# A change to a kernel

A Trainium2 kernel in raw Bass. Each change is traced through the code before it is run; then its result is given, and at the end why.

## The inputs

The reference program's inputs, by name, type and shape:

~~~text
x: float32 [3125, 128]
src: int32 [53125]
dst: int32 [53125]
edge_attr_128: float32 [53125, 128]
L0_gnn_W_fs: float32 [128, 64]
L0_gnn_b_fs: float32 [64]
L0_gnn_W_gn: float32 [128, 128]
L0_gnn_b_gn: float32 [128]
L0_gnn_W_gin: float32 [64, 128]
L0_gnn_b_gin: float32 [128]
L1_gnn_u: float32 [16, 128]
L1_gnn_W1: float32 [128, 512]
L1_gnn_b1: float32 [128]
L1_gnn_W2: float32 [128, 384]
L1_gnn_b2: float32 [128]
~~~

## The kernel

This version passes the check below. Parts that the changes do not touch are left out, as marked.

~~~python
import concourse.bass as bass
from concourse import mybir
from contextlib import ExitStack
N_NODES, N_EDGES, F, FE = 3125, 53125, 128, 64
P = 128
NT = -(-N_NODES // P)
NPAD = NT * P
TG = 4
GROUPS = [range(t, min(t + TG, NT)) for t in range(0, NT, TG)]
NG = len(GROUPS)
AHEAD = 2
CH = 512
TPC = CH // P
RING = 4
RING2 = 8
NCH = -(-N_EDGES // (CH * RING2)) * RING2
EPAD = NCH * CH
HALF = EPAD // 2
NCH1 = NCH // 2
EC = EPAD // P
TPG = TPC - 1
NSPLIT = 3
HC = EC // NCH1
EPS = 1e-5
DST_PAD = NPAD
MID = 2048
SKIP = 1 << 17
def gnn_program(nc, x, src1, src_hot, src2, dst, edge_t, w_fs, b_fs, w_gn, b_gn, w_gin, b_gin, u, w1_t, b1,
                w2_t, b2, out):
    fp32, bf16, i32, u8 = mybir.dt.float32, mybir.dt.bfloat16, mybir.dt.int32, mybir.dt.uint8
    fp16 = mybir.dt.float16
    ALU = mybir.AluOpType
    ACT = mybir.ActivationFunctionType
    with ExitStack() as ctx:
        def sb(name, shape, dt=fp32):
            return ctx.enter_context(nc.sbuf_tensor(name, shape, dt))
        def sem(name):
            return ctx.enter_context(nc.semaphore(name))
        def sems(name, n):
            return [sem(f"{name}{i}") for i in range(n)]
        p_tab = nc.dram_tensor("p_tab", (NPAD, FE), fp32).ap()
        b_tab = nc.dram_tensor("b_tab", (NPAD, F), fp32).ap()
        same_dram = nc.dram_tensor("same_dram", (1, EPAD), u8).ap()
        max_rows = nc.dram_tensor("max_rows", (HALF, 2 * FE), fp32).ap()
        seed_rows = nc.dram_tensor("seed_rows", (EPAD, F), fp32).ap()
        sum_rows = nc.dram_tensor("sum_rows", (EPAD, F), fp32).ap()
# ... lines 47 to 53 left out
        ident_bf = sb("ident_bf", [P, P], bf16)
        ident_h = sb("ident_h", [P, P], fp16)
# ... lines 56 to 71 left out
        stats = sb("stats", [P, NT, 6])
        mv = sb("mv", [P, NT, 2])
        std = sb("std", [P, NT])
        rstd = sb("rstd", [P, NT])
        shift = sb("shift", [P, NT])
        h = sb("h", [P, 2, TG, F])
        agg2_t = sb("agg2_t", [P, 2, TG, P])
        res = sb("res", [P, 2, TG, F])
        p_out = sb("p_out", [P, NT, FE])
        agg1 = p_out
        carry = sb("carry", [P, FE])
        carried = ht[:, :, 0:FE]
        agg1_t = sb("agg1_t", [FE, 2, TG, P])
        place = sb("place", [P, HALF], u8)
        same1 = place[:, :]
        ab = place[:, 0:4 * NT * 2 * F].bitcast(fp32).rearrange("p (t c) -> p t c", t=NT)
        agg2 = ab
        dst_hi = sb("dst_hi", [P, EC], bf16)
        dst_lo = sb("dst_lo", [P, EC], bf16)
        same_row = sb("same_row", [P, EC], u8)
        same2 = sb("same2", [P, EPAD], u8)
        sizes = [2 * NT * NSPLIT * FE, 2 * NT * P, 2 * 2 * NT * 2 * P, 4 * NT * FE]
        ends = [sum(sizes[:n + 1]) for n in range(len(sizes))]
        parts, node_wide, hot_src, rest = (same2[:, e - n:e].bitcast(dt)
                                           for e, n, dt in zip(ends, sizes, (bf16, fp16, bf16, fp32)))
        parts = parts.rearrange("p (t c) -> p t c", t=NT)
        node_wide = node_wide.rearrange("p (t e) -> p t e", t=NT)
        hot_src = hot_src.rearrange("p (k t h e) -> p k t h e", k=2, t=NT, h=2)
        rest = rest.rearrange("p (t f) -> p t f", t=NT)
        src_i = sb("src_i", [P, NCH1, 2], i32)
        src_m = sb("src_m", [P, 2, 2], fp16)
        row_parts = sb("row_parts", [P, 2, NSPLIT, 2, FE], bf16)
        hot_lo = sb("hot_lo", [P, 2, HC, P], bf16)
        hot_hi = sb("hot_hi", [P, 2, HC, NT], bf16)
        count = sb("count", [NT, P])
        upto = sb("upto", [NT, P])
        end_row = sb("end_row", [NT, P])
        before = sb("before", [NT, 1])
        seg_end = sb("seg_end", [P, NT])
# ... lines 111 to 133 left out
        ps = [ctx.enter_context(nc.psum_tensor(f"ps{i}", [P, 2 * CH], fp32)) for i in range(4)]
        bank = [ps[i // 2][:, (i % 2) * CH:(i % 2 + 1) * CH] for i in range(8)]
        hist = bank[4][0:NT, 0:P]
        seg_ps = bank[4][:, P:P + 2 * NT]
        before_ps = bank[4][0:NT, 2 * P:2 * P + 1]
        bias_ps = bank[5][:, 0:2 * F]
        row_ps = bank[5][:, 0:2 * NSPLIT * FE]
        src_ps = [bank[6 + k][:, 0:P].bitcast(fp16).rearrange("p (h e) -> p h e", h=2) for k in range(2)]
        x_loaded = sems("x_loaded", NG)
        w0_loaded = sem("w0_loaded")
        w12_loaded = sem("w12_loaded")
        dst_loaded = sem("dst_loaded")
        mid_loaded = sem("mid_loaded")
# ... lines 147 to 159 left out
        b_made = sem("b_made")
        a_ready = sem("a_ready")
        b_ready = sem("b_ready")
# ... lines 163 to 180 left out
        src_loaded = sem("src_loaded")
# ... lines 182 to 184 left out
        parts_ready = sem("parts_ready")
        staged = sem("staged")
        spread = sem("spread")
        hot_src_ready = sem("hot_src_ready")
        row_made = sem("row_made")
        row_split = sem("row_split")
        zeroed = sem("zeroed")
        pick1_loaded = sems("pick1_loaded", RING)
        got1 = sems("got1_", RING)
        turn = sem("turn")
        rows_t = sem("rows_t")
        hot_ready = sem("hot_ready")
        hist_added = sem("hist_added")
# ... lines 198 to 214 left out
        b_stored = sem("b_stored")
        seeded = sem("seeded")
        pick2_loaded = sems("pick2_loaded", RING2)
        got2 = sems("got2_", RING2)
# ... lines 219 to 222 left out
        summed = sem("summed")
# ... lines 224 to 233 left out
        out_prod = sem("out_prod")
        out_pre = sem("out_pre")
        out_ready = sem("out_ready")
        out_stored = sem("out_stored")
        max_rows_half = max_rows.rearrange("r (h f) -> (r h) f", h=2)
        block = ctx.enter_context(nc.Block())
        @block.sync
        def _(sp):
            x_v = x.rearrange("(t p) f -> p t f", p=P)
            def load_row(to, row, done):
                sp.dma_start(to, row.unsqueeze(0).to_broadcast([P, to.shape[-1]])).then_inc(done, 16)
            for q, g in enumerate(GROUPS):
                sp.dma_start(xs[:, g.start:g.stop, :], x_v[:, g.start:g.stop, :]).then_inc(x_loaded[q], 16)
# ... lines 247 to 249 left out
                    sp.dma_start(dst_before[:, :], dst[:, 0:EPAD].rearrange("o (p c) -> (o p) c", p=P)
                                 ).then_inc(dst_loaded, 16)
                if q == 1:
                    sp.dma_start(w0[:, 0:FE], w_fs).then_inc(w0_loaded, 16)
                    load_row(bias_p[:, :], b_fs, w0_loaded)
                    sp.dma_start(w0[:, FE:], w_gn).then_inc(w0_loaded, 16)
            sp.dma_start(src_i[:, :, :].rearrange("p g h -> p (g h)"), src_hot).then_inc(src_loaded, 16)
            seed_blocks = seed_rows.rearrange("(g p r) f -> g p (r f)", p=P, r=2 * TPC)
            def feed1(i, k):
                g = RING * i + k
                if not isinstance(i, int):
                    sp.wait_ge(got1[k], 16 * 2 * TPG * i)
                sp.dma_start(pick[:, k, 0:2 * TPG], src1[bass.ds(g, 1), :, :].rearrange("o p c -> (o p) c")
                             ).then_inc(pick1_loaded[k], 16)
            def zero1(i, k):
                g = RING * i + k
                sp.dma_start(seed_blocks[bass.ds(g, 1), :, :].rearrange("o p c -> (o p) c"), zeros[:, :]
                             ).then_inc(zeroed, 16)
# ... lines 268 to 277 left out
            for q, g in enumerate(GROUPS):
                sp.wait_ge(p_relued, q + 1)
                sp.dma_start(p_v[:, g.start:g.stop, :], p_out[:, g.start:g.stop, :]).then_inc(p_stored, 16)
            sp.dma_start(mid_i[:, :], dst[0:1, HALF:HALF + 1].to_broadcast([P, 1])).then_inc(mid_loaded, 16)
            load_row(bias_g2[:, 0, :], b_gn, w12_loaded)
            load_row(bias_g2[:, 1, :], b_gin, w12_loaded)
            load_row(bias_12[:, 0, :], b1, w12_loaded)
            load_row(bias_12[:, 1, :], b2, w12_loaded)
            sp.dma_start(wgin[:, :], w_gin).then_inc(w12_loaded, 16)
            sp.dma_start(w1[:, :, :], w1_t.rearrange("(b p) f -> p b f", p=P)).then_inc(w12_loaded, 16)
            sp.dma_start(w2[:, :, :], w2_t.rearrange("(b p) f -> p b f", p=P)).then_inc(w12_loaded, 16)
            sp.dma_start(u0[:, :], u[0:1, :].rearrange("o f -> f o"), allow_slow_non_contiguous=True).then_inc(w12_loaded, 16)
            sp.wait_ge(consts, 1)
            for k in range(RING):
# ... lines 292 to 296 left out
            for k in range(RING):
                sp.wait_ge(stored1[k], 16 * (NCH1 // RING))
            sp.dma_start(carry[:, :], max_rows[HALF - 1:HALF, 0:FE].to_broadcast([P, FE])).then_inc(carry_loaded, 16)
            b_v = b_tab.rearrange("(t p) f -> p t f", p=P)
            sp.wait_ge(row_made, NCH1)
            piece = EPAD // NG // P * P
            for q, g in enumerate(GROUPS):
                e0, e1 = q * piece, (q + 1) * piece if q + 1 < NG else EPAD
                sp.wait_ge(agg1_got[q], 16 * len(g))
                sp.dma_start(same2[:, e0:e1], same_dram[0:1, e0:e1].to_broadcast([P, e1 - e0])).then_inc(same2_loaded, 16)
                sp.wait_ge(b_ready, q + 1)
                sp.dma_start(b_v[:, g.start:g.stop, :], ab[:, g.start:g.stop, F:2 * F]).then_inc(b_stored, 16)
            seed_chunks = seed_rows.rearrange("(c p r) f -> c p (r f)", p=P, r=TPC)
            def feed2(i, k):
                c, k4 = RING2 * i + k, k % RING
                if not isinstance(i, int):
                    sp.wait_ge(got2[k], 16 * TPC * i)
                elif k < RING:
                    sp.wait_ge(got1[k], 16 * 2 * TPG * (NCH1 // RING))
                sp.dma_start(pick[:, k, 0:TPC], src2[bass.ds(c, 1), :, :].rearrange("o p c -> (o p) c")
                             ).then_inc(pick2_loaded[k], 16)
                if not isinstance(i, int) or k >= RING:
                    sp.wait_ge(summed, c - RING + 1)
                sp.dma_start(edges[:, k4, :], edge_t[bass.ds(c, 1), :, :].rearrange("o p c -> (o p) c")
                             ).then_inc(edges_loaded[k4], 16)
                if isinstance(i, int) and k == 0:
                    sp.wait_ge(seeded, 16 * NT)
                sp.dma_start(seeds[:, k4, :, :].rearrange("p r f -> p (r f)"),
                             seed_chunks[bass.ds(c, 1), :, :].rearrange("o p c -> (o p) c")
                             ).then_inc(seeds_loaded[k4], 16)
            for k in range(RING2):
                feed2(0, k)
# ... lines 329 to 338 left out
            sp.dma_start(out[N_NODES - left:, :], xs[0:left, NT - 1, :]).then_inc(out_stored, 16)
            sp.wait_ge(out_stored, 16 * (sum(g.start < N_NODES // P for g in GROUPS) + 1))
        @block.gpsimd
        def _(pool):
# ... lines 343 to 382 left out
            for k in range(RING):
                pool.wait_ge(stored1[k], 16 * (NCH1 // RING))
            for t in range(NT):
                nc.gpsimd.indirect_dma_start(
                    out=agg1[:, t, :], out_offset=None, in_=max_rows_half[:, :],
                    in_offset=bass.IndirectOffsetOnAxis(ap=max_at[:, t:t + 1], axis=0),
                ).then_inc(agg1_got[t // TG], 16)
            pool.wait_ge(zeroed, 16 * NCH1)
            for t in range(NT):
                pool.wait_ge(a_ready, t // TG + 1)
                nc.gpsimd.indirect_dma_start(
                    out=seed_rows[:, :], out_offset=bass.IndirectOffsetOnAxis(ap=seed_at[:, t:t + 1], axis=0),
                    in_=ab[:, t, 0:F], in_offset=None, bounds_check=EPAD - 1, oob_is_err=False,
                ).then_inc(seeded, 16)
            pool.wait_ge(b_stored, 16 * NG)
            pool.wait_ge(rows_t, NCH1)
            def gather2(i, k):
                c = RING2 * i + k
                pool.wait_ge(pick2_loaded[k], 16 * i + 16)
                if not isinstance(i, int):
                    pool.wait_ge(summed, c - RING2 + 1)
                pool.sem_inc(turn, 1)
                for j in range(TPC):
                    nc.gpsimd.indirect_dma_start(
                        out=rows[:, k, j, :], out_offset=None, in_=b_tab[:, :],
                        in_offset=bass.IndirectOffsetOnAxis(ap=pick[:, k, j:j + 1], axis=0),
                    ).then_inc(got2[k], 16)
            for k in range(RING2):
                gather2(0, k)
# ... lines 412 to 414 left out
            for k in range(RING):
                pool.wait_ge(stored2[k], 16 * (NCH // RING))
            pool.wait_ge(b_stored, 16 * NG)
            for t in range(NT):
                nc.gpsimd.indirect_dma_start(
                    out=agg2[:, t, 0:F], out_offset=None, in_=sum_rows[:, :],
                    in_offset=bass.IndirectOffsetOnAxis(ap=last_at[:, t:t + 1], axis=0),
                ).then_inc(agg2_got[t // TG], 16)
        @block.scalar
        def _(act):
            def norm_std(q, phase):
                n, g = phase * NG + q, GROUPS[q]
                act.wait_ge(var_done, n + 1)
                nc.scalar.activation(std[:, g.start:g.stop], mv[:, g.start:g.stop, 1], ACT.Sqrt,
                                     bias=eps[:, 0:1]).then_inc(std_done, 1)
            def relu_ht(q, phase):
                n, g = phase * NG + q, GROUPS[q]
                act.wait_ge(ht_made, n + 1)
                nc.scalar.activation(ht[:, g.start:g.stop, :].rearrange("p t f -> p (t f)"),
                                     bank[n % 2][:, 0:len(g) * P], ACT.Relu).then_inc(ht_ready, 1)
            act.wait_ge(dve_consts, 1)
            nc.scalar.activation(std[:, 0:1], eps[:, 0:1], ACT.Sqrt).then_inc(act_warm, 1)
            act.wait_ge(act_warm, 1)
            for q in range(AHEAD):
                norm_std(q, 0)
# ... lines 440 to 451 left out
            def store1(i, k):
                g = RING * i + k
                act.wait_ge(back1, g + 1)
                if not (isinstance(i, int) and i == 0):
                    act.wait_ge(stored1[k], 16 * i)
                nc.scalar.copy(back[:, k, :], bank[2 + k % 2]).then_inc(copied1, 1)
                act.wait_ge(copied1, g + 1)
                act.dma_start(max_chunks[bass.ds(g, 1), :, :].rearrange("o p c -> (o p) c"), back[:, k, :]
                              ).then_inc(stored1[k], 16)
            def split_row(i, k):
                g = RING * i + k
                act.wait_ge(row_made, g + 1)
                if not (isinstance(i, int) and g < 2):
                    act.wait_ge(rows_t, g - 1)
                nc.scalar.copy(row_parts[:, k % 2, :, :, :],
                               row_ps.rearrange("p (h s f) -> p s h f", h=2, s=NSPLIT)).then_inc(row_split, 1)
# ... lines 468 to 479 left out
            def copy_agg1(q):
                m = len(GROUPS[q])
                act.wait_ge(agg1_turned, q + 1)
                if q >= 2:
                    act.wait_ge(gin_done, q - 1)
                nc.scalar.copy(agg1_t[:, q % 2, 0:m, :].rearrange("p t f -> p (t f)"), bank[2][0:FE, 0:m * P]
                               ).then_inc(agg1_t_ready, 1)
# ... lines 487 to 489 left out
            for q, g in enumerate(GROUPS):
                relu_ht(q, 1)
                if q + AHEAD < NG:
                    copy_agg1(q + AHEAD)
                act.wait_ge(b_made, q + 1)
                nc.scalar.copy(ab[:, g.start:g.stop, F:2 * F],
                               bank[6][:, 0:len(g) * F].rearrange("p (t f) -> p t f", f=F)).then_inc(b_ready, 1)
                if q + AHEAD < NG:
                    norm_std(q + AHEAD, 1)
            sum_chunks = sum_rows.rearrange("(c p r) f -> c p (r f)", p=P, r=TPC)
            def relu2(i, k):
                c = RING2 * i + k
                act.wait_ge(pre_ready, c + 1)
                nc.scalar.activation(msg[:, k % 2, :], msg[:, k % 2, :], ACT.Relu).then_inc(relued, 1)
            def store2(i, k):
                c, k4 = RING2 * i + k, k % RING
                act.wait_ge(back2, c + 1)
                if not isinstance(i, int) or c >= RING:
                    act.wait_ge(stored2[k4], 32 * i + 16 * (k // RING))
                nc.scalar.copy(back[:, k4, :], bank[4 + k % 2]).then_inc(copied2, 1)
                act.wait_ge(copied2, c + 1)
                act.dma_start(sum_chunks[bass.ds(c, 1), :, :].rearrange("o p c -> (o p) c"), back[:, k4, :]
                              ).then_inc(stored2[k4], 16)
            for k in range(RING2):
                relu2(0, k)
                if k > 0:
                    store2(0, k - 1)
            with act.Fori(1, NCH // RING2) as i:
                for k in range(RING2):
                    relu2(i, k)
                    store2(i if k else i - 1, (k - 1) % RING2)
            store2(NCH // RING2 - 1, RING2 - 1)
            for q, g in enumerate(GROUPS):
                m = len(g)
                act.wait_ge(agg2_turned, q + 1)
                if q >= 2:
                    act.wait_ge(out_prod, q - 1)
                nc.scalar.copy(agg2_t[:, q % 2, 0:m, :].rearrange("p t f -> p (t f)"), bank[7][:, 0:m * P]
                               ).then_inc(agg2_t_ready, 1)
        @block.vector
        def _(dve):
# ... lines 531 to 533 left out
            dve.wait_ge(iota_ready, 1)
            nc.vector.tensor_scalar(node_m[:, :], node_i[:, :], MID, None, ALU.subtract).then_inc(node_m_ready, 1)
            def norm_stats(q, phase):
                n, g = phase * NG + q, GROUPS[q]
                for t in g:
                    last = nc.vector.bn_stats(stats[:, t, :], xs[:, t, :])
                last.then_inc(stats_done, 1)
                dve.wait_ge(stats_done, n + 1)
                for t in g:
                    last = nc.vector.bn_aggr(mv[:, t, :], stats[:, t, :])
                last.then_inc(var_done, 1)
            def norm_scale(q, phase):
                n, g = phase * NG + q, GROUPS[q]
                g0, g1 = g.start, g.stop
                dve.wait_ge(std_done, n + 1)
                nc.vector.reciprocal(rstd[:, g0:g1], std[:, g0:g1]).then_inc(rstd_done, 1)
                dve.wait_ge(rstd_done, n + 1)
                nc.vector.scalar_tensor_tensor(out=shift[:, g0:g1], in0=mv[:, g0:g1, 0], scalar=-1.0,
                                               in1=rstd[:, g0:g1], op0=ALU.mult, op1=ALU.mult
                                               ).then_inc(norm_ready, 1)
            def make_p(q):
                g = GROUPS[q]
                m = len(g)
                dve.wait_ge(p_made, q + 1)
                nc.vector.tensor_tensor(p_out[:, g.start:g.stop, :],
                                        bank[2 + q % 2][:, 0:m * FE].rearrange("p (t f) -> p t f", f=FE),
                                        bias_p[:, :].unsqueeze(1).to_broadcast([P, m, FE]), ALU.add).then_inc(p_pre, 1)
                dve.wait_ge(p_pre, q + 1)
                nc.vector.tensor_scalar_max(p_out[:, g.start:g.stop, :], p_out[:, g.start:g.stop, :], 0.0
                                            ).then_inc(p_relued, 1)
# ... lines 564 to 566 left out
            dve.wait_ge(dst_loaded, 32)
            nc.vector.tensor_tensor(same_row[:, :], dst_now[:, :], dst_before[:, :], ALU.is_equal).then_inc(same_made, 1)
            for q in range(NG):
                norm_scale(q, 0)
# ... lines 571 to 579 left out
            nc.vector.tensor_copy(ident_bf[:, :], ident[:, :])
            nc.vector.tensor_copy(ident_h[:, :], ident[:, :]).then_inc(idents_ready, 1)
            def stage(i, k):
                g = RING * i + k
                if not (isinstance(i, int) and g < 2):
                    dve.wait_ge(spread, g - 1)
                nc.vector.tensor_scalar(src_m[:, k % 2, :], src_i[:, bass.ds(g, 1), :].rearrange("p o h -> p (o h)"),
                                        MID, None, ALU.subtract).then_inc(staged, 1)
            dve.wait_ge(src_loaded, 16)
            stage(0, 0)
            stage(0, 1)
            dve.wait_ge(hi_made, 1)
            nc.vector.tensor_tensor(rest[:, :, :], p_out[:, :, :], parts[:, :, 0:FE], ALU.subtract).then_inc(rest_made, 1)
            for q, g in enumerate(GROUPS):
                dve.wait_ge(g_made, q + 1)
# ... lines 595 to 601 left out
            nc.vector.tensor_scalar(dst_hi_i[:, :], dst_now[:, :], 7, None, ALU.arith_shift_right)
            nc.vector.tensor_scalar(dst_lo_i[:, :], dst_now[:, :], P - 1, None, ALU.bitwise_and).then_inc(split_dst, 1)
            dve.wait_ge(split_dst, 1)
            nc.vector.tensor_copy(dst_hi[:, :], dst_hi_i[:, :])
# ... lines 606 to 613 left out
            dve.wait_ge(w12_loaded, 16 * 8)
            nc.vector.tensor_copy(u0_wide[:, :], u0[:, 0:1].to_broadcast([P, P])).then_inc(u0_ready, 1)
            nc.vector.tensor_tensor(bias_g[:, :], bias_g2[:, 0, :], bias_g2[:, 1, :], ALU.add).then_inc(bias_ready, 1)
            dve.wait_ge(bias_ready, 1)
# ... lines 618 to 623 left out
            def hots(i, k):
                g = RING * i + k
                dve.wait_ge(spread, g + 1)
                if not (isinstance(i, int) and g < 2):
                    dve.wait_ge(row_made, g - 1)
                nc.vector.tensor_tensor(hot_src[:, k % 2, :, :, :],
                                        src_ps[k % 2].unsqueeze(1).to_broadcast([P, NT, 2, P]),
                                        node_wide[:, :, :].unsqueeze(2).to_broadcast([P, NT, 2, P]), ALU.is_equal
                                        ).then_inc(hot_src_ready, 1)
# ... lines 633 to 673 left out
            def link(ins):
                step[0] += 1
                ins.then_inc(seg_step, 1)
                dve.wait_ge(seg_step, step[0])
# ... lines 678 to 703 left out
            def nlink(ins):
                nstep[0] += 1
                ins.then_inc(node_step, 1)
                dve.wait_ge(node_step, nstep[0])
            def clean_agg1(q):
                g0, g1 = GROUPS[q].start, GROUPS[q].stop
                dve.wait_ge(agg1_got[q], 16 * (g1 - g0))
                nlink(nc.vector.tensor_tensor(agg1[:, g0:g1, :], agg1[:, g0:g1, :],
                                              filled[:, g0:g1].unsqueeze(2).to_broadcast([P, g1 - g0, FE]), ALU.mult))
                nc.vector.tensor_tensor(agg1[:, g0:g1, :], agg1[:, g0:g1, :], carried[:, g0:g1, :], ALU.max
                                        ).then_inc(agg1_ready, 1)
            def add_gin(q):
                g0, g1 = GROUPS[q].start, GROUPS[q].stop
                dve.wait_ge(gin_done, q + 1)
                nc.vector.tensor_tensor(xs[:, g0:g1, :], xs[:, g0:g1, :],
                                        bank[3][:, 0:(g1 - g0) * F].rearrange("p (t f) -> p t f", f=F), ALU.add
                                        ).then_inc(x1_ready, 1)
                dve.wait_ge(x1_ready, q + 1)
            def norm(q):
                n = NG + q
                norm_scale(q, 1)
                dve.wait_ge(norm_ready, n + 1)
                dve.wait_ge(ht_made, n - 1)
                for j, t in enumerate(GROUPS[q]):
                    last = nc.vector.tensor_scalar(h[:, n % 2, j, :], xs[:, t, :], rstd[:, t:t + 1], shift[:, t:t + 1],
                                                   ALU.mult, ALU.add)
                last.then_inc(h_ready, 1)
# ... lines 731 to 746 left out
                                        bias_a[:, :].unsqueeze(1).to_broadcast([P, g1 - g0, F]), ALU.add
                                        ).then_inc(a_ready, 1)
                if q + AHEAD < NG:
                    norm(q + AHEAD)
            def fill2(i, k):
                c = RING2 * i + k
                peeled = isinstance(i, int)
                dve.wait_ge(seeds_t, c + 1)
                if not peeled or k > 0:
                    dve.wait_ge(filled2, c)
                nc.vector.tensor_tensor_scan(fill[:, k % 2, :], same2[:, bass.ds(CH * c, CH)], bank[k % 2],
                                             fill[:, (k + 1) % 2, CH - 1:CH], ALU.mult, ALU.add
                                             ).then_inc(filled2, 1)
            def join2(i, k):
                c = RING2 * i + k
                peeled = isinstance(i, int)
                dve.wait_ge(summed, c + 1)
                dve.wait_ge(filled2, c + 1)
                if not peeled or k >= 2:
                    dve.wait_ge(scanned2, c - 1)
                nc.vector.tensor_tensor(msg[:, k % 2, :], fill[:, k % 2, :], bank[2 + k % 2], ALU.add
                                        ).then_inc(pre_ready, 1)
            def scan2(i, k):
                c = RING2 * i + k
                peeled = isinstance(i, int) and i == 0
                dve.wait_ge(relued, c + 1)
                if not peeled or k > 0:
                    dve.wait_ge(scanned2, c)
                if not peeled or k >= 2:
                    dve.wait_ge(back2, c - 1)
                nc.vector.tensor_tensor_scan(scan[:, k % 2, :], same2[:, bass.ds(CH * c, CH)], msg[:, k % 2, :],
                                             scan[:, (k + 1) % 2, CH - 1:CH], ALU.mult, ALU.add
                                             ).then_inc(scanned2, 1)
            dve.wait_ge(same2_loaded, 16 * NG)
            for k in range(RING2):
                fill2(0, k)
                if k > 0:
                    scan2(0, k - 1)
                join2(0, k)
            with dve.Fori(1, NCH // RING2) as i:
                for k in range(RING2):
                    fill2(i, k)
                    scan2(i if k else i - 1, (k - 1) % RING2)
                    join2(i, k)
            scan2(NCH // RING2 - 1, RING2 - 1)
            def clean_agg2(q):
                g0, g1 = GROUPS[q].start, GROUPS[q].stop
                dve.wait_ge(agg2_got[q], 16 * (g1 - g0))
                nc.vector.tensor_tensor(agg2[:, g0:g1, 0:F], agg2[:, g0:g1, 0:F],
                                        filled[:, g0:g1].unsqueeze(2).to_broadcast([P, g1 - g0, F]), ALU.mult
                                        ).then_inc(agg2_ready, 1)
            clean_agg2(0)
            for q in range(NG):
# ... lines 800 to 804 left out
                nc.vector.tensor_tensor(res[:, q % 2, 0:m, :],
                                        bank[q][:, 0:m * F].rearrange("p (t f) -> p t f", f=F),
                                        bias_y[:, :].unsqueeze(1).to_broadcast([P, m, F]), ALU.add).then_inc(out_pre, 1)
                dve.wait_ge(out_pre, q + 1)
                nc.vector.scalar_tensor_tensor(out=xs[:, g0:g1, :].rearrange("p t f -> p (t f)"),
# ... lines 810 to 813 left out
        def _(pe):
            def turn_h(q, phase):
                n = phase * NG + q
                pe.wait_ge(h_ready, n + 1)
                if n >= 2:
                    pe.wait_ge(ht_ready, n - 1)
                for j in range(len(GROUPS[q])):
                    last = nc.tensor.transpose(bank[n % 2][:, j * P:(j + 1) * P], h[:, n % 2, j, :], ident[:, :])
                last.then_inc(ht_made, 1)
            def times(to, q, weights, made, stop=True):
                w = weights.shape[-1]
                for j, t in enumerate(GROUPS[q]):
                    last = nc.tensor.matmul(to[:, j * w:(j + 1) * w], ht[:, t, :], weights, start=True, stop=stop)
                last.then_inc(made, 1)
# ... lines 828 to 846 left out
            def spread_src(i, k):
                g = RING * i + k
                pe.wait_ge(staged, g + 1)
                if not (isinstance(i, int) and g < 2):
                    pe.wait_ge(hot_src_ready, g - 1)
                for half in range(2):
                    last = nc.tensor.transpose(src_ps[k % 2][:, half, :],
                                               src_m[:, k % 2, half:half + 1].to_broadcast([P, P]), ident_h[:, :])
                last.then_inc(spread, 1)
            def make_rows(i, k):
                g = RING * i + k
                pe.wait_ge(hot_src_ready, g + 1)
                if not (isinstance(i, int) and g < 1):
                    pe.wait_ge(row_split, g)
                for half in range(2):
                    for t in range(NT):
                        last = nc.tensor.matmul(row_ps[:, half * NSPLIT * FE:(half + 1) * NSPLIT * FE],
                                                hot_src[:, k % 2, t, half, :], parts[:, t, :],
                                                start=(t == 0), stop=(t == NT - 1))
                last.then_inc(row_made, 1)
# ... lines 867 to 917 left out
            def turn_agg1(q):
                pe.wait_ge(agg1_ready, q + 1)
                if q > 0:
                    pe.wait_ge(agg1_t_ready, q)
                for j, t in enumerate(GROUPS[q]):
                    last = nc.tensor.transpose(bank[2][0:FE, j * P:(j + 1) * P], agg1[:, t, :], ident[:, :])
                last.then_inc(agg1_turned, 1)
            def gin(q):
                pe.wait_ge(agg1_t_ready, q + 1)
                if q > 0:
                    pe.wait_ge(x1_ready, q)
                for j in range(len(GROUPS[q])):
                    last = nc.tensor.matmul(bank[3][:, j * F:(j + 1) * F], agg1_t[:, q % 2, j, :], wgin[:, :],
                                            start=True, stop=True)
                last.then_inc(gin_done, 1)
# ... lines 933 to 935 left out
            for q in range(NG):
# ... lines 937 to 940 left out
                if q > 0:
                    pe.wait_ge(b_ready, q)
                times(bank[6], q, w1[:, 1, :], b_made)
                if q + AHEAD < NG:
                    gin(q + AHEAD)
                if q > 0:
                    pe.wait_ge(a_ready, q)
                times(bank[5], q, w1[:, 0, :], a_made)
            pe.wait_ge(x1_ready, NG)
            pe.wait_ge(ht_ready, 2 * NG)
            def front2(i, k):
                c, k4 = RING2 * i + k, k % RING
                peeled = isinstance(i, int)
                pe.wait_ge(seeds_loaded[k4], 32 * i + 16 * (k // RING) + 16)
                if not peeled or k >= 2:
                    pe.wait_ge(filled2, c - 1)
                for j in range(TPC):
                    last = nc.tensor.transpose(bank[k % 2][:, j::TPC], seeds[:, k4, j, :], ident[:, :])
                last.then_inc(seeds_t, 1)
                pe.wait_ge(edges_loaded[k4], 32 * i + 16 * (k // RING) + 16)
                if not peeled or k >= 2:
                    pe.wait_ge(pre_ready, c - 1)
                nc.tensor.matmul(bank[2 + k % 2], w1[:, 2, :], edges[:, k4, :], start=True, stop=False)
                pe.wait_ge(got2[k], 16 * TPC * (i + 1))
                for j in range(TPC):
                    last = nc.tensor.matmul(bank[2 + k % 2][:, j * P:(j + 1) * P], rows[:, k, j, :], ident[:, :],
                                            start=False, stop=(j == TPC - 1))
                last.then_inc(summed, 1)
            def back_2(i, k):
                c = RING2 * i + k
                peeled = isinstance(i, int) and i == 0
                pe.wait_ge(scanned2, c + 1)
                if not peeled or k >= 2:
                    pe.wait_ge(copied2, c - 1)
                for j in range(TPC):
                    last = nc.tensor.transpose(bank[4 + k % 2][:, j * P:(j + 1) * P], scan[:, k % 2, j::TPC],
                                               ident[:, :])
                last.then_inc(back2, 1)
            for k in range(RING2):
                front2(0, k)
                if k > 0:
                    back_2(0, k - 1)
            with pe.Fori(1, NCH // RING2) as i:
                for k in range(RING2):
                    front2(i, k)
                    back_2(i if k else i - 1, (k - 1) % RING2)
            back_2(NCH // RING2 - 1, RING2 - 1)
            pe.wait_ge(pre_ready, NCH)
            pe.wait_ge(copied2, NCH)
            for q in range(NG):
                for j, t in enumerate(GROUPS[q]):
                    nc.tensor.matmul(bank[q][:, j * F:(j + 1) * F], ht[:, t, :], w2[:, 0, :], start=(j == 0), stop=False)
            def turn_agg2(q):
                pe.wait_ge(agg2_ready, q + 1)
                if q > 0:
                    pe.wait_ge(agg2_t_ready, q)
                for j, t in enumerate(GROUPS[q]):
                    last = nc.tensor.transpose(bank[7][:, j * P:(j + 1) * P], agg2[:, t, 0:F], ident[:, :])
                last.then_inc(agg2_turned, 1)
# ... lines 1000 to 1006 left out
def kernel(x, src, dst, edge_attr_128, L0_gnn_W_fs, L0_gnn_b_fs, L0_gnn_W_gn, L0_gnn_b_gn, L0_gnn_W_gin,
# ... lines 1008 to 1011 left out
    x, src, dst, e = (np.asarray(a) for a in (x, src, dst, edge_attr_128))
    src_pad = np.concatenate([src, np.zeros(EPAD - N_EDGES, src.dtype)])
    e_pad = np.concatenate([e, np.zeros((EPAD - N_EDGES, F), e.dtype)])
    arrays = {
        "x": np.concatenate([x, np.zeros((NPAD - N_NODES, F), x.dtype)]),
        "src1": src_pad.reshape(2, NCH1, TPC, P).transpose(1, 3, 2, 0)[:, :, :TPG, :].reshape(NCH1, P, 2 * TPG),
        "src_hot": src_pad.reshape(2, NCH1, TPC, P)[:, :, TPG, :].transpose(2, 1, 0).reshape(P, 2 * NCH1),
        "src2": src_pad.reshape(NCH, TPC, P).transpose(0, 2, 1),
        "dst": np.concatenate([np.full(1, -1, dst.dtype), dst, np.full(EPAD - N_EDGES, DST_PAD, dst.dtype)])[None, :],
        "edge_t": e_pad.reshape(NCH, CH, F).transpose(0, 2, 1),
        "w_fs": L0_gnn_W_fs, "b_fs": L0_gnn_b_fs, "w_gn": L0_gnn_W_gn, "b_gn": L0_gnn_b_gn,
        "w_gin": L0_gnn_W_gin, "b_gin": L0_gnn_b_gin, "u": L1_gnn_u, "w1_t": np.asarray(L1_gnn_W1).T,
        "b1": L1_gnn_b1, "w2_t": np.asarray(L1_gnn_W2).T, "b2": L1_gnn_b2,
    }
    arrays = {"in_" + name: np.ascontiguousarray(a) for name, a in arrays.items()}
    nc = bacc.Bacc("TRN2", target_bir_lowering=False, num_devices=1)
    ins = [nc.dram_tensor(name, a.shape, mybir.dt.from_np(a.dtype), kind="ExternalInput").ap()
           for name, a in arrays.items()]
    out = nc.dram_tensor("out", (N_NODES, F), mybir.dt.float32, kind="ExternalOutput").ap()
# ... lines 1031 to 1034 left out
~~~

## The check

Each version is built for the chip and then run in the instruction-level simulator with its race detector on. The run must end, and the outputs must be finite and agree with the reference within bounds. A version can fail by a data race, a semaphore race, a deadlock, NaN or inf, wrong values, a read of memory that it has not written, or a refusal by the build. The simulator fills memory that was never written with NaN and refuses most reads of bytes that still belong to an earlier tile.

## Change 1, to the kernel above

~~~diff
--- before.py
+++ after.py
@@ -20,12 +20,14 @@
 EC = EPAD // P
 TPG = TPC - 1
 NSPLIT = 3
+QUARTERS = [range(NT * n // RING, NT * (n + 1) // RING) for n in range(RING)]
+NHOT = NCH // RING - 1
 HC = EC // NCH1
 EPS = 1e-5
 DST_PAD = NPAD
 MID = 2048
 SKIP = 1 << 17
-def gnn_program(nc, x, src1, src_hot, src2, dst, edge_t, w_fs, b_fs, w_gn, b_gn, w_gin, b_gin, u, w1_t, b1,
+def gnn_program(nc, x, src1, src_hot1, src2, src_hot2, dst, edge_t, w_fs, b_fs, w_gn, b_gn, w_gin, b_gin, u, w1_t, b1,
                 w2_t, b2, out):
     fp32, bf16, i32, u8 = mybir.dt.float32, mybir.dt.bfloat16, mybir.dt.int32, mybir.dt.uint8
     fp16 = mybir.dt.float16
@@ -75,8 +77,11 @@
         rstd = sb("rstd", [P, NT])
         shift = sb("shift", [P, NT])
         h = sb("h", [P, 2, TG, F])
-        agg2_t = sb("agg2_t", [P, 2, TG, P])
-        res = sb("res", [P, 2, TG, F])
+        agg2_t = sb("agg2_t", [P, 2, 2, TG, P])
+        res = agg2_t[:, 1, :, :, :]
+        node_wide = agg2_t[:, :, :, :, :].rearrange("p a k t e -> p (a k t e)").bitcast(fp16)[:, 0:NT * P]
+        node_wide = node_wide.rearrange("p (t e) -> p t e", t=NT)
+        agg2_t = agg2_t[:, 0, :, :, :]
         p_out = sb("p_out", [P, NT, FE])
         agg1 = p_out
         carry = sb("carry", [P, FE])
@@ -86,21 +91,25 @@
         same1 = place[:, :]
         ab = place[:, 0:4 * NT * 2 * F].bitcast(fp32).rearrange("p (t c) -> p t c", t=NT)
         agg2 = ab
+        b_parts = place[:, 0:4 * NT * 2 * F].bitcast(bf16).rearrange("p (t c) -> p t c", t=NT)
+        hot_src2 = p_out[:, :, :].rearrange("p t f -> p (t f)").bitcast(bf16).rearrange("p (t e) -> p t e", t=NT)
         dst_hi = sb("dst_hi", [P, EC], bf16)
         dst_lo = sb("dst_lo", [P, EC], bf16)
         same_row = sb("same_row", [P, EC], u8)
         same2 = sb("same2", [P, EPAD], u8)
-        sizes = [2 * NT * NSPLIT * FE, 2 * NT * P, 2 * 2 * NT * 2 * P, 4 * NT * FE]
+        sizes = [2 * NT * NSPLIT * FE, 2 * 2 * NT * 2 * P, 4 * NT * FE]
         ends = [sum(sizes[:n + 1]) for n in range(len(sizes))]
-        parts, node_wide, hot_src, rest = (same2[:, e - n:e].bitcast(dt)
-                                           for e, n, dt in zip(ends, sizes, (bf16, fp16, bf16, fp32)))
+        parts, hot_src, rest = (same2[:, e - n:e].bitcast(dt)
+                                           for e, n, dt in zip(ends, sizes, (bf16, bf16, fp32)))
         parts = parts.rearrange("p (t c) -> p t c", t=NT)
-        node_wide = node_wide.rearrange("p (t e) -> p t e", t=NT)
         hot_src = hot_src.rearrange("p (k t h e) -> p k t h e", k=2, t=NT, h=2)
         rest = rest.rearrange("p (t f) -> p t f", t=NT)
         src_i = sb("src_i", [P, NCH1, 2], i32)
         src_m = sb("src_m", [P, 2, 2], fp16)
         row_parts = sb("row_parts", [P, 2, NSPLIT, 2, FE], bf16)
+        row_parts2 = row_parts[:, 0, :, :, :].rearrange("p s h f -> p s (h f)")
+        src_i2 = sb("src_i2", [P, NHOT], i32)
+        src_m2 = sb("src_m2", [P, 1], fp16)
         hot_lo = sb("hot_lo", [P, 2, HC, P], bf16)
         hot_hi = sb("hot_hi", [P, 2, HC, NT], bf16)
         count = sb("count", [NT, P])
@@ -137,6 +146,8 @@
         seg_ps = bank[4][:, P:P + 2 * NT]
         before_ps = bank[4][0:NT, 2 * P:2 * P + 1]
         bias_ps = bank[5][:, 0:2 * F]
+        src_ps2 = bank[6][:, 0:P // 2].bitcast(fp16)
+        row_ps2 = bank[7][:, 0:NSPLIT * F]
         row_ps = bank[5][:, 0:2 * NSPLIT * FE]
         src_ps = [bank[6 + k][:, 0:P].bitcast(fp16).rearrange("p (h e) -> p h e", h=2) for k in range(2)]
         x_loaded = sems("x_loaded", NG)
@@ -188,6 +199,15 @@
         hot_src_ready = sem("hot_src_ready")
         row_made = sem("row_made")
         row_split = sem("row_split")
+        b_hi_made = sem("b_hi_made")
+        b_rest_made = sem("b_rest_made")
+        b_mid_made = sem("b_mid_made")
+        b_parts_ready = sem("b_parts_ready")
+        staged2 = sem("staged2")
+        spread2 = sem("spread2")
+        hot2_ready = sem("hot2_ready")
+        quarter_done = sem("quarter_done")
+        row2_split = sem("row2_split")
         zeroed = sem("zeroed")
         pick1_loaded = sems("pick1_loaded", RING)
         got1 = sems("got1_", RING)
@@ -237,6 +257,8 @@
         out_stored = sem("out_stored")
         max_rows_half = max_rows.rearrange("r (h f) -> (r h) f", h=2)
         block = ctx.enter_context(nc.Block())
+        def gathers2(k):
+            return (TPC - 1, int(k == 0)) if k % RING == 0 else (TPC, 0)
         @block.sync
         def _(sp):
             x_v = x.rearrange("(t p) f -> p t f", p=P)
@@ -253,7 +275,8 @@
                     sp.dma_start(w0[:, 0:FE], w_fs).then_inc(w0_loaded, 16)
                     load_row(bias_p[:, :], b_fs, w0_loaded)
                     sp.dma_start(w0[:, FE:], w_gn).then_inc(w0_loaded, 16)
-            sp.dma_start(src_i[:, :, :].rearrange("p g h -> p (g h)"), src_hot).then_inc(src_loaded, 16)
+            sp.dma_start(src_i[:, :, :].rearrange("p g h -> p (g h)"), src_hot1).then_inc(src_loaded, 16)
+            sp.dma_start(src_i2[:, :], src_hot2).then_inc(src_loaded, 16)
             seed_blocks = seed_rows.rearrange("(g p r) f -> g p (r f)", p=P, r=2 * TPC)
             def feed1(i, k):
                 g = RING * i + k
@@ -310,7 +333,8 @@
             def feed2(i, k):
                 c, k4 = RING2 * i + k, k % RING
                 if not isinstance(i, int):
-                    sp.wait_ge(got2[k], 16 * TPC * i)
+                    each, more = gathers2(k)
+                    sp.wait_ge(got2[k], 16 * (each * i + more))
                 elif k < RING:
                     sp.wait_ge(got1[k], 16 * 2 * TPG * (NCH1 // RING))
                 sp.dma_start(pick[:, k, 0:TPC], src2[bass.ds(c, 1), :, :].rearrange("o p c -> (o p) c")
@@ -402,7 +426,8 @@
                 if not isinstance(i, int):
                     pool.wait_ge(summed, c - RING2 + 1)
                 pool.sem_inc(turn, 1)
-                for j in range(TPC):
+                each, more = gathers2(k)
+                for j in range(each + more if isinstance(i, int) else each):
                     nc.gpsimd.indirect_dma_start(
                         out=rows[:, k, j, :], out_offset=None, in_=b_tab[:, :],
                         in_offset=bass.IndirectOffsetOnAxis(ap=pick[:, k, j:j + 1], axis=0),
@@ -504,20 +529,37 @@
             def store2(i, k):
                 c, k4 = RING2 * i + k, k % RING
                 act.wait_ge(back2, c + 1)
-                if not isinstance(i, int) or c >= RING:
+                if not (isinstance(i, int) and c < RING):
                     act.wait_ge(stored2[k4], 32 * i + 16 * (k // RING))
                 nc.scalar.copy(back[:, k4, :], bank[4 + k % 2]).then_inc(copied2, 1)
                 act.wait_ge(copied2, c + 1)
                 act.dma_start(sum_chunks[bass.ds(c, 1), :, :].rearrange("o p c -> (o p) c"), back[:, k4, :]
                               ).then_inc(stored2[k4], 16)
+            def split_row2(i, k):
+                pe_rows = 2 * i + k // RING
+                act.wait_ge(quarter_done, RING * (pe_rows + 1))
+                if not (isinstance(i, int) and i == 0):
+                    act.wait_ge(summed, RING * pe_rows + 1)
+                nc.scalar.copy(row_parts2.rearrange("p s f -> p (s f)"), row_ps2).then_inc(row2_split, 1)
+            def finish2(i, k, last=False):
+                if k % RING == RING - 1 and not (last and k >= RING):
+                    split_row2(i, k)
+                relu2(i, k)
+                if not (isinstance(i, int) and i == 0 and k == 0):
+                    store2(i if k else i - 1, (k - 1) % RING2)
+            act.wait_ge(seeded, 16 * NT)
+            for q, g in enumerate(GROUPS):
+                nc.scalar.copy(b_parts[:, g.start:g.stop, 0:F], ab[:, g.start:g.stop, F:]).then_inc(b_hi_made, 1)
+            for q, g in enumerate(GROUPS):
+                act.wait_ge(b_rest_made, q + 1)
+                nc.scalar.copy(b_parts[:, g.start:g.stop, F:2 * F], h[:, q % 2, 0:len(g), :]).then_inc(b_mid_made, 1)
             for k in range(RING2):
-                relu2(0, k)
-                if k > 0:
-                    store2(0, k - 1)
-            with act.Fori(1, NCH // RING2) as i:
+                finish2(0, k)
+            with act.Fori(1, NCH // RING2 - 1) as i:
                 for k in range(RING2):
-                    relu2(i, k)
-                    store2(i if k else i - 1, (k - 1) % RING2)
+                    finish2(i, k)
+            for k in range(RING2):
+                finish2(NCH // RING2 - 1, k, last=True)
             store2(NCH // RING2 - 1, RING2 - 1)
             for q, g in enumerate(GROUPS):
                 m = len(g)
@@ -585,7 +627,7 @@
                     dve.wait_ge(spread, g - 1)
                 nc.vector.tensor_scalar(src_m[:, k % 2, :], src_i[:, bass.ds(g, 1), :].rearrange("p o h -> p (o h)"),
                                         MID, None, ALU.subtract).then_inc(staged, 1)
-            dve.wait_ge(src_loaded, 16)
+            dve.wait_ge(src_loaded, 32)
             stage(0, 0)
             stage(0, 1)
             dve.wait_ge(hi_made, 1)
@@ -750,7 +792,7 @@
                     norm(q + AHEAD)
             def fill2(i, k):
                 c = RING2 * i + k
-                peeled = isinstance(i, int)
+                peeled = isinstance(i, int) and i == 0
                 dve.wait_ge(seeds_t, c + 1)
                 if not peeled or k > 0:
                     dve.wait_ge(filled2, c)
@@ -759,7 +801,7 @@
                                              ).then_inc(filled2, 1)
             def join2(i, k):
                 c = RING2 * i + k
-                peeled = isinstance(i, int)
+                peeled = isinstance(i, int) and i == 0
                 dve.wait_ge(summed, c + 1)
                 dve.wait_ge(filled2, c + 1)
                 if not peeled or k >= 2:
@@ -777,17 +819,53 @@
                 nc.vector.tensor_tensor_scan(scan[:, k % 2, :], same2[:, bass.ds(CH * c, CH)], msg[:, k % 2, :],
                                              scan[:, (k + 1) % 2, CH - 1:CH], ALU.mult, ALU.add
                                              ).then_inc(scanned2, 1)
+            def stage2(n):
+                if not (isinstance(n, int) and n == 0):
+                    dve.wait_ge(spread2, n)
+                nc.vector.tensor_scalar(src_m2[:, :], src_i2[:, bass.ds(n, 1)], MID, None, ALU.subtract
+                                        ).then_inc(staged2, 1)
+            def hots2(i, k):
+                c, g = RING2 * i + k, QUARTERS[k % RING]
+                dve.wait_ge(spread2, 2 * i + k // RING + 1)
+                if not (isinstance(i, int) and c < RING):
+                    dve.wait_ge(quarter_done, c - RING + 1)
+                nc.vector.tensor_tensor(hot_src2[:, g.start:g.stop, :],
+                                        src_ps2.unsqueeze(1).to_broadcast([P, len(g), P]),
+                                        node_wide[:, g.start:g.stop, :], ALU.is_equal).then_inc(hot2_ready, 1)
+            def work2(i, k, last=False):
+                fill2(i, k)
+                if not (isinstance(i, int) and i == 0 and k == 0):
+                    scan2(i if k else i - 1, (k - 1) % RING2)
+                join2(i, k)
+                if not (last and k + 2 >= RING):
+                    hots2(i + (k + 2) // RING2, (k + 2) % RING2)
+                if k % RING == 0 and not last:
+                    stage2(2 * i + k // RING + 1)
+            stage2(0)
+            for q in range(NG + 1):
+                if q < NG:
+                    g0, g1 = GROUPS[q].start, GROUPS[q].stop
+                    dve.wait_ge(b_hi_made, q + 1)
+                    nc.vector.tensor_tensor(h[:, q % 2, 0:g1 - g0, :], ab[:, g0:g1, F:], b_parts[:, g0:g1, 0:F],
+                                            ALU.subtract).then_inc(b_rest_made, 1)
+                if q == 0:
+                    dve.wait_ge(b_stored, 16 * NG)
+                if q > 0:
+                    g0, g1 = GROUPS[q - 1].start, GROUPS[q - 1].stop
+                    dve.wait_ge(b_mid_made, q)
+                    dve.wait_ge(b_rest_made, min(q + 1, NG))
+                    nc.vector.tensor_tensor(b_parts[:, g0:g1, 2 * F:3 * F], h[:, (q - 1) % 2, 0:g1 - g0, :],
+                                            b_parts[:, g0:g1, F:2 * F], ALU.subtract).then_inc(b_parts_ready, 1)
+            hots2(0, 0)
+            hots2(0, 1)
             dve.wait_ge(same2_loaded, 16 * NG)
             for k in range(RING2):
-                fill2(0, k)
-                if k > 0:
-                    scan2(0, k - 1)
-                join2(0, k)
-            with dve.Fori(1, NCH // RING2) as i:
+                work2(0, k)
+            with dve.Fori(1, NCH // RING2 - 1) as i:
                 for k in range(RING2):
-                    fill2(i, k)
-                    scan2(i if k else i - 1, (k - 1) % RING2)
-                    join2(i, k)
+                    work2(i, k)
+            for k in range(RING2):
+                work2(NCH // RING2 - 1, k, last=True)
             scan2(NCH // RING2 - 1, RING2 - 1)
             def clean_agg2(q):
                 g0, g1 = GROUPS[q].start, GROUPS[q].stop
@@ -950,7 +1028,8 @@
             pe.wait_ge(ht_ready, 2 * NG)
             def front2(i, k):
                 c, k4 = RING2 * i + k, k % RING
-                peeled = isinstance(i, int)
+                peeled = isinstance(i, int) and i == 0
+                hot = k4 == 0 and not (peeled and k == 0)
                 pe.wait_ge(seeds_loaded[k4], 32 * i + 16 * (k // RING) + 16)
                 if not peeled or k >= 2:
                     pe.wait_ge(filled2, c - 1)
@@ -961,10 +1040,16 @@
                 if not peeled or k >= 2:
                     pe.wait_ge(pre_ready, c - 1)
                 nc.tensor.matmul(bank[2 + k % 2], w1[:, 2, :], edges[:, k4, :], start=True, stop=False)
-                pe.wait_ge(got2[k], 16 * TPC * (i + 1))
-                for j in range(TPC):
+                each, more = gathers2(k)
+                pe.wait_ge(got2[k], 16 * (each * (i + 1) + more))
+                for j in range(TPG if hot else TPC):
                     last = nc.tensor.matmul(bank[2 + k % 2][:, j * P:(j + 1) * P], rows[:, k, j, :], ident[:, :],
                                             start=False, stop=(j == TPC - 1))
+                if hot:
+                    pe.wait_ge(row2_split, 2 * i + k // RING)
+                    for part in range(NSPLIT):
+                        last = nc.tensor.matmul(bank[2 + k % 2][:, TPG * P:], row_parts2[:, part, :], ident_bf[:, :],
+                                                start=False, stop=(part == NSPLIT - 1))
                 last.then_inc(summed, 1)
             def back_2(i, k):
                 c = RING2 * i + k
@@ -976,14 +1061,37 @@
                     last = nc.tensor.transpose(bank[4 + k % 2][:, j * P:(j + 1) * P], scan[:, k % 2, j::TPC],
                                                ident[:, :])
                 last.then_inc(back2, 1)
+            def spread2_src(n):
+                pe.wait_ge(staged2, n + 1)
+                if not (isinstance(n, int) and n == 0):
+                    pe.wait_ge(hot2_ready, RING * n)
+                nc.tensor.transpose(src_ps2, src_m2[:, 0:1].to_broadcast([P, P]), ident_h[:, :]).then_inc(spread2, 1)
+            def quarter2(i, k):
+                c = RING2 * i + k
+                pe.wait_ge(hot2_ready, c + 1)
+                if k % RING == 0 and not (isinstance(i, int) and c == 0):
+                    pe.wait_ge(row2_split, 2 * i + k // RING)
+                for t in QUARTERS[k % RING]:
+                    last = nc.tensor.matmul(row_ps2, hot_src2[:, t, :], b_parts[:, t, 0:NSPLIT * F],
+                                            start=(t == 0), stop=(t == NT - 1))
+                last.then_inc(quarter_done, 1)
+            def work2(i, k, last=False):
+                front2(i, k)
+                if k % RING == 2 and not last:
+                    spread2_src(2 * i + k // RING + 1)
+                if not (last and k >= RING):
+                    quarter2(i, k)
+                if not (isinstance(i, int) and i == 0 and k == 0):
+                    back_2(i if k else i - 1, (k - 1) % RING2)
+            spread2_src(0)
+            pe.wait_ge(b_parts_ready, NG)
             for k in range(RING2):
-                front2(0, k)
-                if k > 0:
-                    back_2(0, k - 1)
-            with pe.Fori(1, NCH // RING2) as i:
+                work2(0, k)
+            with pe.Fori(1, NCH // RING2 - 1) as i:
                 for k in range(RING2):
-                    front2(i, k)
-                    back_2(i if k else i - 1, (k - 1) % RING2)
+                    work2(i, k)
+            for k in range(RING2):
+                work2(NCH // RING2 - 1, k, last=True)
             back_2(NCH // RING2 - 1, RING2 - 1)
             pe.wait_ge(pre_ready, NCH)
             pe.wait_ge(copied2, NCH)
@@ -1015,8 +1123,9 @@
     arrays = {
         "x": np.concatenate([x, np.zeros((NPAD - N_NODES, F), x.dtype)]),
         "src1": src_pad.reshape(2, NCH1, TPC, P).transpose(1, 3, 2, 0)[:, :, :TPG, :].reshape(NCH1, P, 2 * TPG),
-        "src_hot": src_pad.reshape(2, NCH1, TPC, P)[:, :, TPG, :].transpose(2, 1, 0).reshape(P, 2 * NCH1),
+        "src_hot1": src_pad.reshape(2, NCH1, TPC, P)[:, :, TPG, :].transpose(2, 1, 0).reshape(P, 2 * NCH1),
         "src2": src_pad.reshape(NCH, TPC, P).transpose(0, 2, 1),
+        "src_hot2": src_pad.reshape(NCH, TPC, P)[RING::RING, TPG, :].T,
         "dst": np.concatenate([np.full(1, -1, dst.dtype), dst, np.full(EPAD - N_EDGES, DST_PAD, dst.dtype)])[None, :],
         "edge_t": e_pad.reshape(NCH, CH, F).transpose(0, 2, 1),
         "w_fs": L0_gnn_W_fs, "b_fs": L0_gnn_b_fs, "w_gn": L0_gnn_W_gn, "b_gn": L0_gnn_b_gn,
~~~

### Trace

1. Hunks in order.
- Constants: QUARTERS and NHOT are added. NCH is 104, NCH1 is 52, NT is 25, NG is 7, so NHOT is 25 and the quarters are 0-5, 6-11, 12-17, 18-24.
- Buffers: `agg2_t` and `res` become one tensor that also holds `node_wide`. `b_parts` aliases `place`/`ab`, `hot_src2` aliases `p_out`, and `row_parts2` aliases `row_parts`. `src_i2` and `src_m2` are new, and `same2` loses `node_wide`.
- PSUM: `src_ps2` is in bank 6, `row_ps2` in bank 7.
- Semaphores: nine new ones.
- sync/pool: `gathers2` changes the `got2` counts, and `src_i2` gets a load.
- scalar: `split_row2`, `finish2` and the copies into `b_parts`.
- vector: `stage2`, `hots2`, `work2` and the residual loop.
- tensor: the hot matmuls in `front2`, plus `spread2_src`, `quarter2` and `work2`.
- host: `src_hot2`.

2. Shapes. `src_pad.reshape(104,4,128)[4::4, 3, :]` picks chunks 4, 8, ..., 100, which is 25 rows. Transposed it is [128, 25], matching `src_i2`. The new tensor holds 2048 fp32 per partition, or 4096 fp16, and `node_wide` takes 3200. `hot_src2` needs 3200 bf16 and `p_out` has 6400 bytes. `b_parts` is 25 x 512 bf16, or 25600 bytes, within 26624. `row_ps2` is 384 fp32, inside one bank. Extra SBUF is about 102 bytes. All fit.

3. Does `node_wide` survive phase 2? `agg2_t` is next written after `agg2_turned`, which follows `agg2_got`, which follows every `stored2`. `res` is written later still. The last `hots2` precedes that, so it closes. The writer of `node_wide` is left out.

4. `got2` counts. Slot 0 issues four gathers on trip 0 and three afterwards. The wait `16 * (each * (i + 1) + more)` gives 64 at i=0, 112 at i=1 and 640 at i=12. The increments reach 64, 112 and 640. Slot 4 issues three per trip: 48, 96, and 624 at the end. The other slots issue four. `feed2` at i=1, k=0 waits for 64. Equal everywhere.

5. Pipeline, first trips. DVE `work2(0,0)` runs `hots2(0,2)` and `stage2(1)`; `work2(0,1)` runs `hots2(0,3)`. PE at k=2 runs `spread2_src(1)`, needing `staged2` 2 and `hot2_ready` 4, both supplied without waiting on that PE point. `hots2(0,4)` waits for `spread2` 2 and `quarter_done` 1; PE supplies both before its next front. ACT at k=3 waits for `quarter_done` 4, which `quarter2(0,3)` gives, then makes `row2_split` 1. `front2(0,4)` waits for 1. No cycle.

6. Middle and last trips. At i=1, k=0, `front2` waits for `row2_split` 2, which ACT makes at i=0, k=7 (`pe_rows` 1, `quarter_done` 8, `summed` 5). In the last trip (i=12), `hots2` runs for k+2 in {2, 3}, giving 100 hots in total. Quarters run for k<4, also 100. `spread2_src` stops after index 24 (i=11, k=6), and `stage2` also stops at 24 (i=11, k=4: 2*11+1+1). `split_row2` at k=3 makes 25, and `front2(12,4)` waits for 25. Balanced.

7. The splitting of `b`. Per node tile, bytes 0-511 of `ab` are a-values and 512-1023 are b-values. Part 0 (0-255) and part 1 (256-511) overwrite a-values after `act.wait_ge(seeded, 16 * NT)`. Part 2 (512-767) overwrites b-values: the DRAM store is covered by `b_stored`, and the residual's read by `b_rest_made`. The reads of `h` by ACT are released by `b_mid_made` before reuse. These cross-engine accesses are ordered.

8. Is the ACT read of `ab[:, 24, F:]` ordered after ACT's own write of it? The write increments `b_ready` to 7. The next printed wait is `seeded`, which comes from `a_ready`. `a_ready` 7 follows `a_made` 7, and PE waited only `pe.wait_ge(b_ready, q)`, that is 6, before it. No printed wait covers 7. The Trainium skill's VectorE page says a same-engine read-after-write is not made safe by the DRAIN, and adds one ScalarE case, though it also says one intervening DVE op removes the staleness. Here six copies stand in between. It stays a possible race, weaker than a cross-engine one.

9. Bank 6 has a new user, so who read it last? In the node loop, PE `times(bank[6], q, w1[:, 1, :], b_made)` writes it, and ACT `nc.scalar.copy(ab[:, g.start:g.stop, F:2 * F], bank[6][:, 0:len(g) * F]...)` reads it and makes `b_ready` q+1. For q=6 that reads `bank[6][:, 0:128]` and makes `b_ready` 7. PE releases the bank only through `if q > 0: pe.wait_ge(b_ready, q)`, whose last value is 6.

10. The next PE write to bank 6 is now `spread2_src(0)`, a transpose into `src_ps2 = bank[6][:, 0:P // 2]`. PE's printed waits after its last b matmul are `b_ready`≥... none further, `a_ready` 6, `x1_ready` 7, `ht_ready` 14, then `staged2` 1. Could each imply `b_ready` 7?
- `a_ready` 6 concerns the previous group.
- `x1_ready` is DVE's add, made before the norm of group 6.
- `ht_ready` 14 comes from `relu_ht(6, 1)`, which ACT issues before the b copy.
- `staged2` 1 comes from `stage2(0)`, whose n==0 branch has no wait. DVE issues it after its a-add of group 6, which needs bank 5 data, not the ACT copy.

11. So from `b_made` 7 two paths fork: ACT reads bank 6, while PE does the a matmul, DVE adds it and stages, and PE transposes into the same columns. Nothing printed joins them. The later `pe.wait_ge(b_parts_ready, NG)` would imply the ACT copy, but it stands after `spread2_src(0)`. DVE lines 731 to 746 are left out; the a-add needs only bank 5. The skill's PSUM page says a TensorE write and a ScalarE read on one bank and quadrant at once is a collision, and the engines run independently.

12. Bank 7's first write by `quarter2(0,0)` comes after `b_parts_ready` 7 and `hot2_ready` 1, hence after ACT's whole node loop. `hots2(0,0)` overwrites `agg1` after DVE's a-adds, with the `agg1` transposes already consumed through `gin_done`. Both close.

13. Forecast: counts, shapes and the pipeline hold, so no deadlock or count fault is expected. The fault met first is the unordered pair on bank 6, ACT's copy for group 6 against PE's transpose in `spread2_src(0)`. The unwaited `b_ready` 7 before ACT's first pass over `b_parts` comes second. Both are data races, and a race detector is expected to report one even if the timing happens to be kind.

Verdict before the run: it fails with a data race (chance of passing: 13 in 100).

### Result

The version failed with a data race.

~~~text
PsumBankConflict: PSUM bank conflict (core 0): PE WRITE(ps3) and the earlier Activation READ(ps3) both use PSUM bank 6, partitions 0-31, and nothing orders them: the earlier instruction is Activation instruction #202 and engine PE is only synchronized with Activation instructions through #201.
Prior Instruction I-1370 : ACT TensorCopy wait:S[b_made]>=7 out=[dt.float32@place_set+6272:[[6656, 128], [1, 128]]] in=[dt.float32@ps3_set:[[1024, 128], [1, 128]]]  update:S[b_ready]++1
Current Instruction I-4116 :  PE Matmult wait:S[staged2]>=1 out=[dt.float16@ps3_set:[[2048, 128], [1, 128]]] in=[dt.float16@ident_h_set:[[128, 128], [1, 128]], dt.float16@src_m2_set:[[1, 128], [0, 128]]] start_tensor_calc=True stop_tensor_calc=True is_transpose=True tile_size=(128, 128) tile_position=(0, 0)  update:S[spread2]++1
~~~

## Trying a fix

Steps 9 to 11 found this fault: Activation #202 reads `ps3`, bank 6, and increments `b_ready`, while PE, synchronized only through #201, transposes on `staged2` 1. PE must wait for `b_ready` 7 first. Step 8's pair needs the same count before ACT's `b_parts` copies.

~~~diff
--- before.py
+++ after.py
@@ -548,4 +548,5 @@
                 if not (isinstance(i, int) and i == 0 and k == 0):
                     store2(i if k else i - 1, (k - 1) % RING2)
+            act.wait_ge(b_ready, NG)
             act.wait_ge(seeded, 16 * NT)
             for q, g in enumerate(GROUPS):
@@ -1084,4 +1085,5 @@
                 if not (isinstance(i, int) and i == 0 and k == 0):
                     back_2(i if k else i - 1, (k - 1) % RING2)
+            pe.wait_ge(b_ready, NG)
             spread2_src(0)
             pe.wait_ge(b_parts_ready, NG)
~~~

`b_ready` reaches exactly 7, and its last copy depends only on `b_made` 7, which PE issues before the new wait, so neither wait can deadlock. The transpose then follows the bank 6 read, and ACT's first pass follows its own writes. The counts of `quarter_done`, `spread2` and `row2_split` balance on recount. The remaining risk is a later race or a value fault that the first stop hid, perhaps against a left-out line. Chance of passing: 82 in 100.

The patched version failed with a data race.

~~~text
RaceCondition: Single-core race (core 0)
WRITE(h) without proper synchronization with prior op READ(h) which is DVE instruction #506, but this WRITE is only synchronized with DVE instructions through #505.
Prior Instruction I-2328 : DVE TensorTensor wait:S[b_rest_made]>=2 out=[dt.bfloat16@place_set+256:[[13312, 128], [512, 4], [1, 128]]] in=[dt.float32@h_set:[[1024, 128], [1, 512]], dt.bfloat16@place_set+128:[[13312, 128], [512, 4], [1, 128]]] op=AluOpType.subtract  update:S[b_parts_ready]++1
Current Instruction I-2330 : DVE TensorTensor wait:S[b_hi_made]>=3 out=[dt.float32@h_set:[[1024, 128], [1, 512]]] in=[dt.float32@place_set+2176:[[6656, 128], [256, 4], [1, 128]], dt.bfloat16@place_set+4096:[[13312, 128], [512, 4], [1, 128]]] op=AluOpType.subtract  update:S[b_rest_made]++1
~~~

### A second try, on top of the first

The run shows no bank 6 conflict any more; a second fault that the first one hid now shows. DVE I-2328 reads `h[:, 0]` for group 0 at q=1, as DVE #506, and increments `b_parts_ready` to 1. DVE I-2330 is the q=2 residual, which overwrites `h[:, 0]` after waiting only for `b_hi_made` 3. `b_mid_made` 1 releases ACT's read, and `b_rest_made` 2 precedes #506, so DVE is synchronized only through #505. The change's residual loop counts on queue order there. From q=2 on, each write of `h[:, q % 2]` must wait for the part 2 subtract of group q-2, which makes `b_parts_ready` q-1. One wait in the loop covers groups 2 to 6. `stage2`, `hots2` and `split_row2` already get such release through other engines.

~~~diff
--- before.py
+++ after.py
@@ -848,4 +848,6 @@
                     g0, g1 = GROUPS[q].start, GROUPS[q].stop
                     dve.wait_ge(b_hi_made, q + 1)
+                    if q >= 2:
+                        dve.wait_ge(b_parts_ready, q - 1)
                     nc.vector.tensor_tensor(h[:, q % 2, 0:g1 - g0, :], ab[:, g0:g1, F:], b_parts[:, g0:g1, 0:F],
                                             ALU.subtract).then_inc(b_rest_made, 1)
~~~

Iteration q-1 issues the subtract that makes `b_parts_ready` q-1, so the wait at iteration q is always satisfiable and orders the read of `h` before its overwrite. The final count stays 7 for PE. Recounted same-engine reuse of `hot_src2`, `src_m2`, `row_parts2` and `res` closes through PE. A later race that both stops hid, likely against a left-out line, is the risk that remains. Chance of passing: 83 in 100.

The patched version passed the check.

The pass confirms the bank 6 wait and the `h` wait. The second try's "The run shows no bank 6 conflict any more" rests on a run that stopped early; the pass bears it out. ACT's wait for `b_ready` was never tested alone. The patch cures both faults and keeps the change, giving up the overlap of the first transpose with ACT's last copy. It was not run on a chip.

## Why change 1 failed

Steps 9 to 11 stand. In the earlier passing kernel nothing printed wrote bank 6 after the node loop until the output matmuls, which stand behind `pe.wait_ge(copied2, NCH)`.

The deciding rule comes from the message and from the Trainium skill's PSUM page: two engines on one bank and quadrant must be ordered. By that page, a PE write and a ScalarE read that overlap raise `PSUM_COLLISION`, and the reads mostly return wrong data. A late copy could also read overwritten columns. A chip could be harmed whenever the two coincide; how often is not run.

The second fault has its own rule: the check also wants a wait or an explicit drain between DVE's read of SBUF bytes and its own later write of them, and, as the second message shows, queue order does not count. Whether a chip would be harmed by this second fault the runs do not show. Before the change nothing printed rewrote `h` after the node loop, where PE's transposes stood between its uses.

The trace in hindsight. The forecast was right for the first fault: steps 9 to 11 decided it.

Step 6 is false in "makes at i=0, k=7 (`pe_rows` 1, `quarter_done` 8, `summed` 5)". `if not (isinstance(i, int) and i == 0)` skips the `summed` wait there. ACT's earlier `relu2(0, 4)` waits for `pre_ready` 5, and `join2(0, 4)` had waited for `summed` 5, so the overwrite is still ordered.

Step 7 missed that DVE rewrites `h[:, q % 2]` after its own read. The second run stopped there, and the patched version closes it with `dve.wait_ge(b_parts_ready, q - 1)`. Step 13 did not name this fault. Whether the `b_ready` pair that it put second would have stopped a run before it is not known, because the first try had already ordered that pair.

Step 8's doubt, ACT reading its own group 6 output, is not settled: the first try already added `act.wait_ge(b_ready, NG)`, so whether the checker would have objected is not run.

Step 3 left the writer of `node_wide` open, because those lines are left out.

To carry over. When a change gives a PSUM bank a new writer after a loop, check that the writing engine has waited for the loop's last reader: an in-loop wait of the form `q` stops one group short of `NG`. When it rotates a buffer, check also the engine's own last read of the slot.
